# A change to a kernel

A Trainium2 kernel in raw Bass. Each change is traced through the code before it is run; then its result is given, and at the end why.

## The inputs

From the reference program:

~~~python
kernel_name = 'mk_seq_preln_d1_jaxref_r4_d991a8'
_drawn_inputs = setup_inputs
def setup_inputs(seed: int=0):
    np.random.seed(seed)
    _w = jnp.asarray
    def _L0_attn_setup():
        import jax, jax.numpy as jnp
        import numpy as np
        D_MODEL = 256
        N_HEADS = 16
        D_K = D_MODEL // N_HEADS
        THETA = 10000.0
        def _rope(x, pos):
            half = D_K // 2
            inv_freq = THETA ** (-jnp.arange(0, half, dtype=jnp.float32) * 2.0 / D_K)
            ang = pos[:, None].astype(jnp.float32) * inv_freq[None, :]
            cos, sin = (jnp.cos(ang), jnp.sin(ang))
            x1, x2 = (x[..., 0::2], x[..., 1::2])
            r1 = x1 * cos - x2 * sin
            r2 = x1 * sin + x2 * cos
            out = jnp.stack([r1, r2], axis=-1).reshape(x.shape)
            return out
        key = jax.random.key(seed)
        ks = jax.random.split(key, 5)
        b, s = (4, 512)
        sc = 1.0 / np.sqrt(D_MODEL)
        return {'x': jax.random.normal(ks[0], (b, s, D_MODEL), dtype=jnp.float32), 'Wq': jax.random.normal(ks[1], (D_MODEL, D_MODEL), dtype=jnp.float32) * sc, 'Wk': jax.random.normal(ks[2], (D_MODEL, D_MODEL), dtype=jnp.float32) * sc, 'Wv': jax.random.normal(ks[3], (D_MODEL, D_MODEL), dtype=jnp.float32) * sc, 'Wo': jax.random.normal(ks[4], (D_MODEL, D_MODEL), dtype=jnp.float32) * sc}
    _L0_attn_in = _L0_attn_setup()
    def _L0_ffn_setup():
        import jax, jax.numpy as jnp
        import numpy as np
        INT8_MAX = 127.0
        def _absmax_scale(x, axes):
            amax = jnp.max(jnp.abs(x), axis=axes, keepdims=True)
            return jnp.maximum(amax, 1e-12) / INT8_MAX
        key = jax.random.key(seed)
        k1, k2 = jax.random.split(key)
        lhs = jax.random.normal(k1, (4, 2048, 256), dtype=jnp.float32)
        rhs = jax.random.normal(k2, (256, 256), dtype=jnp.float32)
        return {'lhs': lhs, 'rhs': rhs}
    _L0_ffn_in = _L0_ffn_setup()
    _d = {'L0_attn_x': _L0_attn_in['x'], 'L0_attn_Wq': _L0_attn_in['Wq'], 'L0_attn_Wk': _L0_attn_in['Wk'], 'L0_attn_Wv': _L0_attn_in['Wv'], 'L0_attn_Wo': _L0_attn_in['Wo'], 'L0_ffn_rhs': _L0_ffn_in['rhs']}
    _x0 = _d['L0_attn_x']
    _d['L0_attn_x'] = jax.random.normal(jax.random.fold_in(jax.random.key(seed), 1), (8, 1024, 256), dtype=_x0.dtype)
    del _x0
    return _d
def setup_inputs(seed=0):
    import zlib
    import numpy as np
    out = dict(_drawn_inputs(seed))
    spreads = {}
    factors = {}
    for name, (base, spread) in spreads.items():
        noise = np.random.default_rng([zlib.crc32(name.encode()), seed]).standard_normal(out[name].shape)
        drawn = base * np.exp(spread * noise) if base else spread * noise
        out[name] = jnp.asarray(drawn.astype(out[name].dtype))
    for name, factor in factors.items():
        out[name] = (out[name] * factor).astype(out[name].dtype)
    return out
~~~

## The kernel

This version passes the check below. Parts that the changes do not touch are left out, as marked.

~~~python
from contextlib import ExitStack
import numpy as np
import concourse.bass as bass
from concourse import mybir
F32 = mybir.dt.float32
BF16 = mybir.dt.bfloat16
ALU = mybir.AluOpType
ACT = mybir.ActivationFunctionType
AX = mybir.AxisListType
RMAX = bass.bass_isa.ReduceOp.max
P = 128
B, S, D = 8, 1024, 256
HEADS, DK = 16, 16
KH = D // P
SB = S // P
GH = 4
GROUPS = HEADS // GH
HH = P // DK
STACK = 6 * DK
BANK = 512
CHUNKS = S // BANK
EPS = 1e-5
MAGIC = 1.5 * 2.0 ** 23
NEG = -1e38
# ... lines 25 to 33 stand in the diff
DIAGONAL = [n for n, (c, kb) in enumerate(COMBOS) if span(c, kb)[2]]
def max_fills():
    out = []
    for qb in range(SB):
# ... lines 38 to 53 stand in the diff
        return g + 2, range(first, first + FILLS_AT[ci])
# ... lines 55 to 80 stand in the diff
PROLOGUE = [("xt", n) for n in range(4)] + [("qk", n) for n in range(8)] + [("v", n) for n in range(4)]
class Body:
    def __init__(self, b, tail, ahead, used_before):
        self.b, self.tail, self.ahead, self.used_before = b, tail, ahead, used_before
    def side(self, g, ci):
        for kind, n in SIDE.get((g, ci), []):
            if kind in OF_NEXT and not self.ahead or kind in OF_LAST and not self.tail:
                continue
            if kind == "mx" and g == GROUPS - 1 and not self.ahead:
                continue
            yield kind, n
    def order(self):
        return [(g, kind, n) for g in range(GROUPS) for ci in range(NC) for kind, n in self.side(g, ci)]
    def use(self, g, kind, n):
        return self.used_before + self.order().index((g, kind, n))
# ... lines 96 to 101 left out
END_USES = LAST.used_before + len(LAST.order())
def middle(b):
    return Body(b, True, True, PROLOGUE_USES + len(FIRST.order()) + (b - 1) * MID_USES)
def attention_quantised_kernel(nc, x, wqT, wkT, wvT, woT, rhs, cosT, sinT, out):
# ... lines 106 to 108 left out
    q_scratch = nc.dram_tensor("q_scratch", [B, 3, D, S], BF16, kind="Internal").ap()
    k_scratch = nc.dram_tensor("k_scratch", [B, 3, D, S], BF16, kind="Internal").ap()
# ... lines 111 to 113 left out
    with ExitStack() as ctx:
        def sb(name, shape, dt):
            return ctx.enter_context(nc.sbuf_tensor(name, shape, dt))
        def psum(name, shape, dt):
            return ctx.enter_context(nc.psum_tensor(name, shape, dt))
        def sem(name):
            return ctx.enter_context(nc.semaphore(name))
# ... lines 121 to 129 stand in the diff
        ident_b = sb("ident_b", [P, P], BF16)
        mask = sb("mask", [P, GH, P], BF16)
        minus_half = sb("minus_half", [P, SB], F32)
        xt = sb("xt", [P, SB, D], F32)
# ... lines 134 to 138 left out
        raw = [sb(f"raw_{z}", [P, S], F32) for z in "qk"]
        swapped = [sb(f"swapped_{z}", [P, S], F32) for z in "qk"]
        rotated = sb("rotated", [P, BANK], F32)
        parts = [sb(f"parts_{z}", [P, 3, S], BF16) for z in "qk"]
        v_all = sb("v_all", [P, SB, D], F32)
        stack = [[sb(f"stack_{z}{g}", [P, GH, S], BF16) for g in range(GROUPS)] for z in "qk"]
        v_unit = [sb(f"v_unit{n}", [P, SB, GH, 2 * DK], F32) for n in range(2)]
        probs = [sb(f"probs{n}", [P, GH, BANK], F32) for n in range(2)]
        maxima = sb("maxima", [P, 2, SB, GH], F32)
        neg_max = sb("neg_max", [P, SB, GH], F32)
        neg_max_parts = sb("neg_max_parts", [P, SB, GH, 2], BF16)
        max_rows = sb("max_rows", [2 * GH, S], BF16)
# ... lines 151 to 153 left out
        sums = sb("sums", [HH * SB, P], F32)
        recips = sb("recips", [P, S], F32)
        res = sb("res", [P, SB, D], F32)
        stats2 = sb("stats2", [P, 2, 6], F32)
        mean_var2 = sb("mean_var2", [P, 2, 2], F32)
        var_eps2 = sb("var_eps2", [P, 2], F32)
        rstd2 = sb("rstd2", [P, 2], F32)
        xn2 = sb("xn2", [P, 2, D], F32)
# ... lines 162 to 172 stand in the diff
        weights_loaded = sem("weights_loaded")
        tables_loaded = sem("tables_loaded")
        consts_f = sem("consts_f")
        consts_ready = sem("consts_ready")
# ... lines 177 to 191 left out
        max_taken = sem("max_taken")
        neg_max_step = sem("neg_max_step")
        max_rows_placed = sem("max_rows_placed")
        scores_ready = sem("scores_ready")
        exp_done = sem("exp_done")
        diagonal_masked = sem("diagonal_masked")
        values_added = sem("values_added")
# ... lines 199 to 211 left out
        def positive(value):
            return not isinstance(value, int) or value > 0
        block = ctx.enter_context(nc.Block())
        @block.sync
        def _(sp):
            def load_x(n):
                sp.dma_start(xt[:, :, :], x_v[n]).then_inc(x_loaded, 16)
# ... lines 219 to 226 left out
            def load_stack(n, g):
# ... lines 228 to 230 left out
                if positive(GROUPS * (n - 1) + g + 1):
                    sp.wait_ge(scores_ready, STEPS * (GROUPS * (n - 1) + g + 1))
# ... lines 233 to 238 left out
                for i in range(GH):
                    sp.dma_start(stack[0][g][STACK:STACK + 2, i, :], no_max[:, :]).then_inc(stack_loaded[g], 16)
            def move_out(b, g, body=None):
                sp.wait_ge(o_copied, 2 * (GROUPS * b + g + 1))
                sp.sem_inc(passed, 1)
                if body is not None:
                    sp.wait_ge(side_ready, body.use(1, "wo", 3) + 1)
# ... lines 246 to 251 left out
            def load_sums(b, h):
                for n in range(2):
                    sp.wait_ge(o_moved[n], 16 * (GH + 1) * (2 * b + h + 1))
                src = sum_scratch[b, HH * h:HH * (h + 1), :].rearrange("h (n s) -> (h n) s", s=P)
                sp.dma_start(sums[:, :], src).then_inc(sums_loaded, 16)
            def spread_recips(b, h):
                sp.wait_ge(sums_inverted, 2 * b + h + 1)
                dst = rec_scratch[b, HH * h:HH * (h + 1), :].rearrange("h (n s) -> (h n) s", s=P)
                sp.dma_start(dst, sums[:, :]).then_inc(recips_stored, 16)
# ... lines 261 to 268 left out
            def load_residual(n):
                if positive(64 * n):
                    sp.wait_ge(out_stored, 64 * n)
                sp.dma_start(res[:, :, :], x_v[n]).then_inc(res_loaded, 16)
            def store_out(n, j):
                sp.wait_ge(out_ready, 4 * n + j + 1)
                sp.dma_start(out_v[n, :, 2 * j:2 * j + 2, :], res[:, 2 * j:2 * j + 2, :]).then_inc(out_stored, 16)
            def run(body):
# ... lines 277 to 279 left out
                if body.tail:
# ... lines 281 to 286 left out
                    load_residual(b - 1)
                    load_stack(b, 3)
                if body.ahead:
# ... lines 290 to 300 stand in the diff
                if body.ahead:
                    store_parts(b + 1, 0, 1)
# ... lines 303 to 308 stand in the diff
                    swap_pairs(1, 0, body.emptied("qk", 5))
                    swap_pairs(1, 1, body.emptied("qk", 7))
                move_out(b, 2)
            load_x(0)
            for w, src in ((wq, wqT), (wk, wkT), (wv, wvT), (wo, woT), (rhs_f, rhs)):
# ... lines 314 to 317 left out
            for h in range(2):
                for z in range(2):
                    swap_pairs(h, z, PROLOGUE.index(("qk", 4 * h + 2 * z + 1)) + 1)
# ... lines 321 to 332 left out
            for j in range(4):
                store_out(B - 1, j)
            sp.wait_ge(out_stored, 64 * B)
            for z in range(2):
                sp.wait_ge(parts_stored[z], 32 * B)
            for n in range(2):
                sp.wait_ge(o_moved[n], 16 * (GH + 1) * 2 * B)
# ... lines 340 to 359 stand in the diff
                q0, w, diagonal = span(c, kb)
                if ci == 0:
                    pe.wait_ge(v_unit_ready, u + 1)
# ... lines 363 to 369 stand in the diff
                    last = nc.tensor.matmul(o_bank[32 * i:32 * (i + 1), q0 - BANK * c:q0 - BANK * c + w],
                                            v_unit[g % 2][:, kb, i, :], probs[ci % 2][:, i, 0:w],
                                            start=(kb == 0), stop=(kb == 4 * c + 3), skip_group_check=True)
                last.then_inc(values_added, 1)
            def max_scores(b, g, f):
                qb, _, h0, heads, k0, kw, diagonal = FILLS[f]
# ... lines 376 to 384 stand in the diff
                for i in range(heads):
                    last = nc.tensor.matmul(bank[:, i, :], stack[0][g][:, h0 + i, P * qb:P * (qb + 1)],
                                            stack[1][g][:, h0 + i, k0:k0 + kw],
                                            start=not diagonal and i == 0, stop=True, skip_group_check=True)
                last.then_inc(max_scores_ready, 1)
            def side(kind, n, use):
                if positive(use):
                    pe.wait_ge(side_free, use)
                half = side_bank[:, :].rearrange("p (s n) -> p s n", s=2)
                if kind == "xt":
                    for s in range(2):
                        for k in range(KH):
                            last = nc.tensor.transpose(side_bank[:, P * (2 * k + s):P * (2 * k + s + 1)],
                                                       xt[:, 2 * n + s, P * k:P * (k + 1)], ident_f[:, :])
                elif kind == "qk":
                    h, z, c = n // 4, n // 2 % 2, n % 2
                    for k in range(KH):
                        last = nc.tensor.matmul(side_bank[:, :], (wq, wk)[z][:, k, P * h:P * (h + 1)],
                                                xnT[:, k, BANK * c:BANK * (c + 1)], start=(k == 0), stop=(k == KH - 1))
                elif kind == "v":
                    for s in range(2):
                        for k in range(KH):
                            last = nc.tensor.matmul(half[:, s, :], xnT[:, k, P * (2 * n + s):P * (2 * n + s + 1)],
                                                    wv[:, k, :], start=(k == 0), stop=(k == KH - 1))
                elif kind == "mx":
                    for t in range(4):
                        lhs = neg_max_parts[:, 4 * n + t, :, :].rearrange("p h a -> p (h a)")
                        last = nc.tensor.matmul(side_bank[0:2 * GH, P * t:P * (t + 1)], lhs, ident_b[:, :],
                                                start=True, stop=True)
                elif kind == "wo":
                    for s in range(2):
                        for k in range(KH):
                            last = nc.tensor.matmul(half[:, s, :], attn[:, k, P * (2 * n + s):P * (2 * n + s + 1)],
                                                    wo[:, k, :], start=(k == 0), stop=(k == KH - 1))
# ... lines 419 to 425 stand in the diff
                        for k in range(KH):
                            last = nc.tensor.matmul(half[:, s, :], quantT[:, s, k, :], rhs_8[:, k, :],
                                                    start=(k == 0), stop=(k == KH - 1))
                last.then_inc(side_ready, 1)
            def side_wait(kind, n, element, unit):
                if kind == "xt":
                    pe.wait_ge(xn_ready, SB * element + 2 * n + 2)
                elif kind == "mx":
                    pe.wait_ge(neg_max_step, 3 * unit + 3)
                elif kind == "wo":
                    pe.wait_ge(attn_scaled, 2 * (element + 1))
                elif kind == "tq":
                    pe.wait_ge(tail_step, 13 * (4 * element + n + 1))
            def run(body):
                b = body.b
                for g in range(GROUPS):
                    for ci in range(NC):
                        if ci + 1 < NC:
                            nxt = (b, g, ci + 1)
                        elif g + 1 < GROUPS:
                            nxt = (b, g + 1, 0)
                        else:
                            nxt = (b + 1, 0, 0) if body.ahead else None
# ... lines 449 to 470 stand in the diff
            for use, (kind, n) in enumerate(PROLOGUE):
                side_wait(kind, n, 0, 0)
                side(kind, n, use)
            for f in range(NF):
                max_scores(0, 0, f)
            for f in range(EARLY):
                max_scores(0, 1, f)
# ... lines 478 to 485 stand in the diff
            run(LAST)
            for n in range(4):
                for step, kind in enumerate(OF_LAST):
                    side_wait(kind, n, B - 1, 0)
                    side(kind, n, END_USES + 3 * n + step)
        @block.scalar
        def _(act):
# ... lines 493 to 504 stand in the diff
                if positive(NC * u + (NC if c else 4)):
                    act.wait_ge(values_added, NC * u + (NC if c else 4))
                if c == 0:
                    if positive(16 * (GH + 1) * (2 * b + g // 2)):
                        act.wait_ge(o_moved[g % 2], 16 * (GH + 1) * (2 * b + g // 2))
                nc.scalar.activation(o_raw[g % 2][:, BANK * c:BANK * (c + 1)], o_bank[:, :], ACT.Copy)\
                    .then_inc(o_copied, 1)
            def empty(kind, n, use, element, unit):
                act.wait_ge(side_ready, use + 1)
                if kind == "xt":
                    src = side_bank[:, :].rearrange("p (k n) -> p k n", k=KH)
                    nc.scalar.activation(xnT[:, :, 2 * P * n:2 * P * (n + 1)], src, ACT.Copy).then_inc(side_free, 1)
                elif kind == "qk":
                    h, z, c = n // 4, n // 2 % 2, n % 2
                    before = ROPE_HALF * (2 * element + h - 1) + 2 * ROPE_OPS * (z + 1)
                    if not (isinstance(element, int) and element == 0 and h == 0):
                        if positive(before):
                            act.wait_ge(rope_step, before)
                    nc.scalar.activation(raw[z][:, BANK * c:BANK * (c + 1)], side_bank[:, :], ACT.Copy)\
                        .then_inc(side_free, 1)
                elif kind == "v":
                    if positive(GROUPS * element):
                        act.wait_ge(v_unit_ready, GROUPS * element)
                    src = side_bank[:, :].rearrange("p (s n) -> p s n", s=2)
                    nc.scalar.activation(v_all[:, 2 * n:2 * n + 2, :], src, ACT.Copy).then_inc(side_free, 1)
                else:
                    if positive(16 * GH * unit):
                        act.wait_ge(max_rows_placed, 16 * GH * unit)
                    nc.scalar.activation(max_rows[:, BANK * n:BANK * (n + 1)], side_bank[0:2 * GH, :], ACT.Copy)\
                        .then_inc(side_free, 1)
                    if n == 1:
                        act.wait_ge(side_free, use + 1)
                        g = place_group[0]
                        for i in range(GH):
                            act.dma_start(stack[0][g][STACK:STACK + 2, i, :], max_rows[2 * i:2 * i + 2, :])\
                                .then_inc(max_rows_placed, 16)
            place_group = [0]
            def run(body):
                b = body.b
                for g in range(GROUPS):
                    for ci in range(NC):
                        exps(b, g, ci)
                        if ci == 0 and g > 0:
                            copy_o(b, g - 1, 1)
                        elif ci == 0 and body.tail:
# ... lines 550 to 560 stand in the diff
                empty("mx", n, len(PROLOGUE) + n, 0, 0)
            run(FIRST)
            with act.Fori(1, B - 1) as b:
# ... lines 564 to 567 left out
        def _(dve):
            def take_max(b, g, f):
                qb, part, h0, heads, _, kw, _ = FILLS[f]
                n = NF * (GROUPS * b + g) + f
                if f == 0:
# ... lines 573 to 579 stand in the diff
                u = GROUPS * b + g
                dve.wait_ge(max_taken, NF * (u + 1))
                nc.vector.tensor_reduce(neg_max[:, :, :], maxima[:, :, :, :].rearrange("p a q h -> p q h a"),
                                        AX.X, ALU.max, negate=True).then_inc(neg_max_step, 1)
                dve.wait_ge(neg_max_step, 3 * u + 1)
                if positive(16 * GH * u):
                    dve.wait_ge(max_rows_placed, 16 * GH * u)
                nc.vector.tensor_copy(neg_max_parts[:, :, :, 0], neg_max[:, :, :]).then_inc(neg_max_step, 1)
                dve.wait_ge(neg_max_step, 3 * u + 2)
                nc.vector.tensor_tensor(neg_max_parts[:, :, :, 1], neg_max[:, :, :], neg_max_parts[:, :, :, 0],
                                        ALU.subtract).then_inc(neg_max_step, 1)
            def statistics(n, k):
                if k == 0:
                    dve.wait_ge(x_loaded, 16 * (n + 1))
                    if positive(17 * n):
                        dve.wait_ge(norm_step, 17 * n)
                    if positive(SB * n):
                        dve.wait_ge(xn_ready, SB * n)
                for s in range(4 * k, 4 * k + 4):
                    nc.vector.bn_stats(stats[:, s, :], xt[:, s, :]).then_inc(norm_step, 1)
# ... lines 600 to 609 left out
            def normalise(n, k):
                dve.wait_ge(rstd_ready, n + 1)
                for s in range(4 * k, 4 * k + 4):
                    nc.vector.tensor_scalar(xt[:, s, :], xt[:, s, :], mean_var[:, s, 0:1], rstd[:, s:s + 1],
                                            ALU.subtract, ALU.mult).then_inc(xn_ready, 1)
            def invert_sums(b, h):
                dve.wait_ge(sums_loaded, 16 * (2 * b + h + 1))
                nc.vector.reciprocal(sums[:, :], sums[:, :]).then_inc(sums_inverted, 1)
            def scale_attn(b, h):
                dve.wait_ge(recips_loaded, 16 * HH * (2 * b + h + 1))
                for n in range(2):
                    dve.wait_ge(o_moved[n], 16 * (GH + 1) * (2 * b + h + 1))
                nc.vector.tensor_tensor(attn[:, h, :], attn[:, h, :], recips[:, :], ALU.mult).then_inc(attn_scaled, 1)
            half = side_bank[:, :].rearrange("p (s n) -> p s n", s=2)
            def add_attention(n, j, use):
                t = 13 * (4 * n + j)
                dve.wait_ge(side_ready, use + 1)
# ... lines 627 to 630 left out
                dve.wait_ge(side_free, use + 1)
# ... lines 632 to 641 left out
            def quantise(n, j):
                t = 13 * (4 * n + j)
                dve.wait_ge(rstd2_ready, 4 * n + j + 1)
                for s in range(2):
                    nc.vector.tensor_scalar(xn2[:, s, :], res[:, 2 * j + s, :], mean_var2[:, s, 0:1],
                                            rstd2[:, s:s + 1], ALU.subtract, ALU.mult).then_inc(tail_step, 1)
                dve.wait_ge(tail_step, t + 7)
                nc.vector.tensor_reduce(row_amax[:, :], xn2[:, :, :], AX.X, ALU.max, apply_absolute_value=True)\
                    .then_inc(tail_step, 1)
                dve.wait_ge(tail_step, t + 8)
                nc.vector.tensor_scalar(row_scale[:, j, :], row_amax[:, :], 1e-12, 1.0 / 127.0, ALU.max, ALU.mult)\
                    .then_inc(tail_step, 1)
                dve.wait_ge(tail_step, t + 9)
                nc.vector.reciprocal(row_inv[:, :], row_scale[:, j, :]).then_inc(tail_step, 1)
                dve.wait_ge(tail_step, t + 10)
                for s in range(2):
# ... lines 658 to 664 stand in the diff
                nc.vector.tensor_scalar(quantT[:, :, :, :], side_b16, -127.0, None, ALU.max).then_inc(side_free, 1)
            def finish_rows(n, j, use):
                dve.wait_ge(side_ready, use + 1)
                if positive(4 * n + j):
                    dve.wait_ge(out_ready, 4 * n + j)
                for s in range(2):
                    last = nc.vector.scalar_tensor_tensor(out=ff_out[:, s, :], in0=half[:, s, :],
                                                          scalar=row_scale[:, j, s:s + 1], in1=rhs_scale[:, :],
                                                          op0=ALU.mult, op1=ALU.mult)
                last.then_inc(side_free, 1)
                dve.wait_ge(side_free, use + 1)
                rows = res[:, 2 * j:2 * j + 2, :]
                nc.vector.tensor_tensor(rows, rows, ff_out[:, :, :], ALU.add).then_inc(out_ready, 1)
            def run(body):
                b = body.b
                for g in range(GROUPS):
                    for ci in range(NC):
# ... lines 682 to 688 stand in the diff
                            if kind == "wo":
                                add_attention(b - 1, n, use)
                            elif kind == "tq":
                                copy_quantT(use)
                            elif kind == "ff":
                                finish_rows(b - 1, n, use)
                        for kind, n in VECTOR_SIDE.get((g, ci), []):
# ... lines 696 to 698 left out
                                normalise(b + 1, n)
                            elif kind == "sums" and (n == 0 or body.tail):
                                invert_sums(b - n, n)
                            elif kind == "scale" and (n == 0 or body.tail):
# ... lines 703 to 709 stand in the diff
            nc.vector.memset(maxima[:, 1, 0:4, :], NEG).then_inc(presets_ready, 1)
            nc.vector.memset(no_max[:, :], 0.0).then_inc(presets_ready, 1)
            for g in range(GROUPS):
                nc.vector.memset(stack[0][g][STACK:P, :, :], 0.0).then_inc(presets_ready, 1)
# ... lines 714 to 731 stand in the diff
            dve.wait_ge(rhs_step, 6)
            nc.vector.tensor_scalar(rhs_8[:, :, :], rhs_f[:, :, :], 127.0, -127.0, ALU.min, ALU.max)\
                .then_inc(rhs_step, 1)
            dve.wait_ge(presets_ready, 2 + GROUPS)
            for f in range(NF):
# ... lines 737 to 746 left out
            for n in range(4):
                use = END_USES + 3 * n
                add_attention(B - 1, n, use)
                quantise(B - 1, n)
                copy_quantT(use + 1)
                finish_rows(B - 1, n, use + 2)
        @block.gpsimd
        def _(pool):
# ... lines 755 to 763 left out
            def rope(n, h, k):
# ... lines 765 to 783 left out
                elif op == 4:
                    pool.wait_ge(rope_step, t + 4)
                    args = (r, rotated[:, :], parts[z][:, 0, cols], ALU.subtract)
                elif op == 5:
                    args = (parts[z][:, 1, cols], rotated[:, :], parts[z][:, 0, cols], ALU.subtract)
                else:
                    pool.wait_ge(rope_step, t + 6)
                    args = (parts[z][:, 2, cols], r, parts[z][:, 1, cols], ALU.subtract)
                nc.gpsimd.tensor_tensor(*args).then_inc(rope_step, 1)
            def lay_out_values(b, g, emptied):
                u = GROUPS * b + g
                if emptied is not None:
                    pool.wait_ge(side_free, emptied)
                    pool.sem_inc(passed, 1)
                if positive(NC * (u - 1)):
                    pool.wait_ge(values_added, NC * (u - 1))
                pool.sem_inc(passed, 1)
                src = v_all[:, :, GH * DK * g:GH * DK * (g + 1)].rearrange("p k (h d) -> p k h d", d=DK)
# ... lines 802 to 808 stand in the diff
                                        pattern=[[0, GH], [1, P]], channel_multiplier=-1)\
                    .then_inc(diagonal_masked, 1)
            def run(body):
                b = body.b
                for g in range(GROUPS):
                    k = 0
                    for ci in range(NC):
# ... lines 816 to 823 left out
                        for kind, n in body.side(g, ci):
                            if kind == "wo":
                                power2(b - 1, n)
                        if g in ROPE_AT and body.ahead:
# ... lines 828 to 837 left out
            for g in range(GROUPS):
                nc.gpsimd.memset(stack[1][g][STACK:P, :, :], 0.0).then_inc(consts_f, 1)
            pool.wait_ge(consts_f, 6 + GROUPS)
            for g in range(GROUPS):
                nc.gpsimd.memset(stack[1][g][STACK:STACK + 2, :, :], 1.0).then_inc(consts_f, 1)
# ... lines 843 to 847 left out
            nc.gpsimd.affine_select(out=mask[:, :, :], in_=mask[:, :, :], compare_op=ALU.is_ge, fill=NEG, base=0,
                                    pattern=[[0, GH], [-1, P]], channel_multiplier=1).then_inc(consts_f, 1)
            pool.wait_ge(consts_f, 9 + 2 * GROUPS)
# ... lines 851 to 857 stand in the diff
                if h == 0:
                    lay_out_values(0, 0, len(PROLOGUE))
            run(FIRST)
            with pool.Fori(1, B - 1) as b:
# ... lines 862 to 895 left out
~~~

## The check

Each version is built for the chip and then run in the instruction-level simulator with its race detector on. The run must end, and the outputs must be finite and agree with the reference within bounds. A version can fail by a data race, a semaphore race, a deadlock, NaN or inf, wrong values, a read of memory that it has not written, or a refusal by the build. The simulator fills memory that was never written with NaN and refuses most reads of bytes that still belong to an earlier tile.

## Change 1, to the kernel above

~~~diff
--- before.py
+++ after.py
@@ -25,9 +25,11 @@
 THETA = 10000.0
 Q_PARTS = (0, 1, 2, 0, 1, 0)
 K_PARTS = (0, 0, 0, 1, 1, 2)
-COMBOS = [(c, kb) for c in range(CHUNKS) for kb in range(4 * (c + 1))]
+COMBOS = [(0, kb) for kb in range(4)] + [(1, kb) for kb in (0, 4, 1, 5, 2, 6, 3, 7)]
 NC = len(COMBOS)
-STEPS = 2 * NC
+STEPS = GH * NC
+RING = 3
+assert STEPS % RING == 0
 def span(c, kb):
     q0 = max(BANK * c, P * kb)
     return q0, BANK * (c + 1) - q0, P * kb >= BANK * c
@@ -38,16 +40,16 @@
         ranges = [(0, 0, P * (qb + 1))] if qb < 4 else [(0, 0, BANK), (1, BANK, P * (qb + 1) - BANK)]
         for part, k0, kw in ranges:
             per = min(GH, BANK // kw)
-            per = {1: 1, 2: 2, 3: 2, 4: 4}[per] if kw != 3 * P else 1
+            per = 1 if kw >= 3 * P else 2 if kw == 2 * P or qb == 0 else 4
             for h0 in range(0, GH, per):
                 out.append((qb, part, h0, per, k0, kw, k0 + kw == P * (qb + 1)))
     return out
 FILLS = max_fills()
 NF = len(FILLS)
-FILLS_AT = [4, 3, 2, 1, 4, 4, 5, 4, 4, 3, 2, 2]
+FILLS_AT = [4, 3, 2, 1, 4, 4, 5, 3, 4, 2, 5, 2]
 AHEAD = 8
 EARLY = sum(FILLS_AT[AHEAD:])
-assert sum(FILLS_AT) == NF == 38 and len(FILLS_AT) == NC
+assert sum(FILLS_AT) == NF and NF % RING == 0 and len(FILLS_AT) == NC
 def fills_at(g, ci):
     if ci >= AHEAD:
         first = sum(FILLS_AT[AHEAD:ci])
@@ -55,26 +57,26 @@
     first = EARLY + sum(FILLS_AT[:ci])
     return g + 1, range(first, first + FILLS_AT[ci])
 SIDE = {
-    (0, 5): [("xt", 0)], (0, 6): [("xt", 1)], (0, 7): [("xt", 2)], (0, 8): [("mx", 0), ("mx", 1)],
-    (0, 9): [("xt", 3)], (0, 10): [("qk", 0)],
-    (1, 0): [("qk", 1)], (1, 1): [("qk", 2)], (1, 2): [("wo", 0)], (1, 3): [("qk", 3)],
-    (1, 4): [("tq", 0), ("wo", 1)], (1, 5): [("ff", 0)], (1, 6): [("tq", 1), ("wo", 2)],
-    (1, 7): [("ff", 1)], (1, 8): [("mx", 0), ("mx", 1), ("tq", 2)], (1, 9): [("ff", 2), ("wo", 3)],
-    (1, 11): [("tq", 3)],
-    (2, 0): [("ff", 3)], (2, 1): [("qk", 4)], (2, 4): [("qk", 5)], (2, 5): [("qk", 6)], (2, 6): [("qk", 7)],
-    (2, 8): [("mx", 0), ("mx", 1)],
+    (0, 5): [("xt", 0)], (0, 6): [("xt", 1)], (0, 7): [("xt", 2)], (0, 8): [("mx", 0)], (0, 9): [("mx", 1)],
+    (0, 10): [("xt", 3)], (0, 11): [("qk", 0)],
+    (1, 0): [("qk", 1)], (1, 1): [("qk", 2)], (1, 2): [("wo", 0)], (1, 3): [("qk", 3)], (1, 4): [("wo", 1)],
+    (1, 5): [("tq", 0)], (1, 6): [("wo", 2)], (1, 7): [("ff", 0)], (1, 8): [("mx", 0)], (1, 9): [("mx", 1)],
+    (1, 10): [("wo", 3)], (1, 11): [("tq", 1)],
+    (2, 0): [("ff", 1)], (2, 1): [("tq", 2)], (2, 2): [("ff", 2)], (2, 3): [("tq", 3)], (2, 4): [("ff", 3)],
+    (2, 5): [("qk", 4)], (2, 6): [("qk", 5)], (2, 7): [("qk", 6)], (2, 8): [("mx", 0)], (2, 9): [("mx", 1)],
+    (2, 10): [("qk", 7)],
     (3, 0): [("v", 0)], (3, 2): [("v", 1)], (3, 4): [("v", 2)], (3, 6): [("v", 3)],
-    (3, 8): [("mx", 0), ("mx", 1)],
+    (3, 8): [("mx", 0)], (3, 9): [("mx", 1)],
 }
 VECTOR_SIDE = {
     (0, 2): [("stats", 0)], (0, 3): [("stats", 1)], (0, 4): [("norm", 0), ("sums", 1)], (0, 5): [("norm", 1)],
     (0, 8): [("scale", 1)],
-    (1, 3): [("quant", 0)], (1, 5): [("quant", 1)], (1, 7): [("quant", 2)], (1, 10): [("quant", 3)],
-    (2, 4): [("sums", 0)], (2, 8): [("scale", 0)],
+    (1, 3): [("quant", 0)], (1, 5): [("quant", 1)], (1, 7): [("quant", 2)], (1, 11): [("quant", 3)],
+    (2, 5): [("sums", 0)], (2, 10): [("scale", 0)],
 }
 ROPE_OPS = 7
 ROPE_HALF = 4 * ROPE_OPS
-ROPE_AT = {1: [0, 2, 2, 1, 3, 4, 3, 3, 3, 3, 2, 2], 3: [2, 2, 2, 1, 3, 3, 3, 3, 3, 2, 2, 2]}
+ROPE_AT = {1: [0, 1, 2, 1, 4, 3, 3, 3, 4, 2, 3, 2], 3: [3, 2, 2, 1, 3, 3, 3, 2, 3, 2, 3, 1]}
 assert all(sum(v) == ROPE_HALF for v in ROPE_AT.values())
 BY_SCALAR = ("xt", "qk", "v", "mx")
 OF_NEXT, OF_LAST = ("xt", "qk", "v"), ("wo", "tq", "ff")
@@ -121,9 +123,7 @@
         wq, wk, wv, wo = (sb(f"w{c}", [P, KH, D], F32) for c in "qkvo")
         rhs_f = sb("rhs_f", [P, KH, D], F32)
         rhs_8 = sb("rhs_8", [P, KH, D], BF16)
-        rhs_amax = sb("rhs_amax", [P, D], F32)
         rhs_scale = sb("rhs_scale", [P, D], F32)
-        rhs_inv = sb("rhs_inv", [P, D], F32)
         cos_t = sb("cos_t", [P, S], F32)
         sin_t = sb("sin_t", [P, S], F32)
         ident_f = sb("ident_f", [P, P], F32)
@@ -162,11 +162,12 @@
         row_amax = sb("row_amax", [P, 2], F32)
         row_scale = sb("row_scale", [P, 4, 2], F32)
         row_inv = sb("row_inv", [P, 2], F32)
-        quant_8 = sb("quant_8", [P, 2, D], BF16)
+        quant_8 = [sb(f"quant_8_{n}", [P, 2, D], BF16) for n in range(2)]
         quantT = sb("quantT", [P, 2, KH, P], BF16)
         ff_out = sb("ff_out", [P, 2, D], F32)
-        scores = [psum(f"scores{n}", [P, 2, BANK], F32) for n in range(2)]
-        max_bank = [psum(f"max_bank{n}", [P, BANK], F32) for n in range(2)]
+        rhs_amax, rhs_inv = ff_out[:, 0, :], ff_out[:, 1, :]
+        scores = [psum(f"scores{n}", [P, BANK], F32) for n in range(RING)]
+        max_bank = [psum(f"max_bank{n}", [P, BANK], F32) for n in range(RING)]
         o_bank = psum("o_bank", [P, BANK], F32)
         side_bank = psum("side_bank", [P, BANK], F32)
         side_b16 = side_bank[:, 0:BANK // 2].bitcast(BF16).rearrange("p (s k n) -> p s k n", s=2, k=KH)
@@ -290,11 +291,10 @@
                     swap_pairs(0, 0, body.emptied("qk", 1))
                     swap_pairs(0, 1, body.emptied("qk", 3))
                 if body.tail:
-                    for j in range(3):
-                        store_out(b - 1, j)
+                    store_out(b - 1, 0)
                 move_out(b, 0, body if body.tail else None)
                 if body.tail:
-                    store_out(b - 1, 3)
+                    store_out(b - 1, 1)
                 if body.ahead:
                     store_parts(b + 1, 0, 0)
                 move_out(b, 1)
@@ -303,6 +303,9 @@
                 load_sums(b, 0)
                 if body.ahead:
                     load_stack(b + 1, 0)
+                if body.tail:
+                    store_out(b - 1, 2)
+                    store_out(b - 1, 3)
                 spread_recips(b, 0)
                 if body.ahead:
                     load_stack(b + 1, 1)
@@ -340,20 +343,17 @@
             sp.wait_ge(recips_stored, 32 * B)
         @block.tensor
         def _(pe):
-            def score_pair(b, g, ci, pair):
+            def key_scores(b, g, ci, i):
                 u = GROUPS * b + g
-                step = STEPS * u + 2 * ci + pair
-                if ci == 0 and pair == 0:
+                step = GH * ci + i
+                if step == 0:
                     pe.wait_ge(max_rows_placed, 16 * GH * (u + 1))
-                if positive(step - 1):
-                    pe.wait_ge(exp_done, step - 1)
+                if positive(STEPS * u + step - RING + 1):
+                    pe.wait_ge(exp_done, STEPS * u + step - RING + 1)
                 q0, w, _ = span(*COMBOS[ci])
                 kb = COMBOS[ci][1]
-                for j in range(2):
-                    i = 2 * pair + j
-                    last = nc.tensor.matmul(scores[pair][:, j, 0:w], stack[1][g][:, i, P * kb:P * (kb + 1)],
-                                            stack[0][g][:, i, q0:q0 + w], start=True, stop=True)
-                last.then_inc(scores_ready, 1)
+                nc.tensor.matmul(scores[step % RING][:, 0:w], stack[1][g][:, i, P * kb:P * (kb + 1)],
+                                 stack[0][g][:, i, q0:q0 + w], start=True, stop=True).then_inc(scores_ready, 1)
             def values(b, g, ci):
                 u = GROUPS * b + g
                 c, kb = COMBOS[ci]
@@ -363,7 +363,7 @@
                 if kb == 0:
                     if positive(2 * u + c):
                         pe.wait_ge(o_copied, 2 * u + c)
-                pe.wait_ge(exp_done, STEPS * u + 2 * ci + 2)
+                pe.wait_ge(exp_done, STEPS * u + GH * (ci + 1))
                 if diagonal:
                     pe.wait_ge(diagonal_masked, len(DIAGONAL) * u + DIAGONAL.index(ci) + 1)
                 for i in range(GH):
@@ -376,9 +376,9 @@
                 n = NF * (GROUPS * b + g) + f
                 if f == 0:
                     pe.wait_ge(stack_loaded[g], 16 * 16 * (b + 1))
-                if positive(n - 1):
-                    pe.wait_ge(max_taken, n - 1)
-                bank = max_bank[f % 2][:, 0:heads * kw].rearrange("p (h k) -> p h k", h=heads)
+                if positive(n - RING + 1):
+                    pe.wait_ge(max_taken, n - RING + 1)
+                bank = max_bank[f % RING][:, 0:heads * kw].rearrange("p (h k) -> p h k", h=heads)
                 if diagonal:
                     nc.tensor.matmul(bank[:, :, kw - P:kw], ident_b[:, :], mask[:, 0:heads, :],
                                      start=True, stop=False, skip_group_check=True)
@@ -419,7 +419,7 @@
                 elif kind == "tq":
                     for s in range(2):
                         for k in range(KH):
-                            last = nc.tensor.transpose(side_b16[:, s, k, :], quant_8[:, s, P * k:P * (k + 1)],
+                            last = nc.tensor.transpose(side_b16[:, s, k, :], quant_8[n % 2][:, s, P * k:P * (k + 1)],
                                                        ident_b[:, :])
                 else:
                     for s in range(2):
@@ -449,22 +449,18 @@
                         gf, fills = fills_at(g, ci)
                         fills = list(fills) if gf < GROUPS or body.ahead else []
                         bf, gf = (b, gf) if gf < GROUPS else (b + 1, gf - GROUPS)
-                        if nxt is not None:
-                            score_pair(*nxt, 0)
-                        for f in fills[0:1]:
-                            max_scores(bf, gf, f)
-                        if nxt is not None:
-                            score_pair(*nxt, 1)
-                        for f in fills[1:2]:
-                            max_scores(bf, gf, f)
-                        for kind, n in body.side(g, ci):
-                            element = b + 1 if kind in OF_NEXT else b - 1
-                            side_wait(kind, n, element, GROUPS * b + g + 1)
-                            side(kind, n, body.use(g, kind, n))
-                        for f in fills[2:3]:
-                            max_scores(bf, gf, f)
+                        for i in range(GH):
+                            if nxt is not None:
+                                key_scores(*nxt, i)
+                            if i == GH - 1:
+                                for kind, n in body.side(g, ci):
+                                    element = b + 1 if kind in OF_NEXT else b - 1
+                                    side_wait(kind, n, element, GROUPS * b + g + 1)
+                                    side(kind, n, body.use(g, kind, n))
+                            for f in fills[i:i + 1]:
+                                max_scores(bf, gf, f)
                         values(b, g, ci)
-                        for f in fills[3:]:
+                        for f in fills[GH:]:
                             max_scores(bf, gf, f)
             pe.wait_ge(consts_ready, 1)
             pe.wait_ge(weights_loaded, 16 * 5)
@@ -478,8 +474,8 @@
             for n in range(2):
                 side_wait("mx", n, 0, 0)
                 side("mx", n, len(PROLOGUE) + n)
-            score_pair(0, 0, 0, 0)
-            score_pair(0, 0, 0, 1)
+            for i in range(GH):
+                key_scores(0, 0, 0, i)
             run(FIRST)
             with pe.Fori(1, B - 1) as b:
                 run(middle(b))
@@ -493,12 +489,12 @@
             def exps(b, g, ci):
                 u = GROUPS * b + g
                 _, w, _ = span(*COMBOS[ci])
-                for pair in range(2):
-                    act.wait_ge(scores_ready, STEPS * u + 2 * ci + pair + 1)
-                    if pair == 0:
-                        if positive(NC * u + ci - 1):
-                            act.wait_ge(values_added, NC * u + ci - 1)
-                    nc.scalar.activation(probs[ci % 2][:, 2 * pair:2 * pair + 2, 0:w], scores[pair][:, :, 0:w],
+                for i in range(GH):
+                    step = GH * ci + i
+                    act.wait_ge(scores_ready, STEPS * u + step + 1)
+                    if i == 0 and positive(NC * u + ci - 1):
+                        act.wait_ge(values_added, NC * u + ci - 1)
+                    nc.scalar.activation(probs[ci % 2][:, i, 0:w], scores[step % RING][:, 0:w],
                                          ACT.Exp, scale=float(DK) ** -0.5).then_inc(exp_done, 1)
             def copy_o(b, g, c):
                 u = GROUPS * b + g
@@ -550,11 +546,12 @@
                             copy_o(b - 1, GROUPS - 1, 1)
                         if ci == 4:
                             copy_o(b, g, 0)
-                        if ci > 0:
-                            for kind, n in body.side(g, ci - 1):
+                        gs, cs = (g, ci - 1) if ci > 0 else (g - 1, NC - 1)
+                        if gs >= 0:
+                            for kind, n in body.side(gs, cs):
                                 if kind in BY_SCALAR:
-                                    place_group[0] = (g + 1) % GROUPS
-                                    empty(kind, n, body.use(g, kind, n), b + 1, GROUPS * b + g + 1)
+                                    place_group[0] = (gs + 1) % GROUPS
+                                    empty(kind, n, body.use(gs, kind, n), b + 1, GROUPS * b + gs + 1)
             for use, (kind, n) in enumerate(PROLOGUE):
                 empty(kind, n, use, 0, 0)
             for n in range(2):
@@ -573,7 +570,7 @@
                     if positive(3 * (GROUPS * b + g)):
                         dve.wait_ge(neg_max_step, 3 * (GROUPS * b + g))
                 dve.wait_ge(max_scores_ready, n + 1)
-                bank = max_bank[f % 2][:, 0:heads * kw].rearrange("p (h k) -> p h k", h=heads)
+                bank = max_bank[f % RING][:, 0:heads * kw].rearrange("p (h k) -> p h k", h=heads)
                 nc.vector.tensor_reduce(maxima[:, part, qb, h0:h0 + heads], bank, AX.X, ALU.max)\
                     .then_inc(max_taken, 1)
             def negate_max(b, g):
@@ -658,7 +655,7 @@
                     nc.vector.tensor_scalar(xn2[:, s, :], xn2[:, s, :], row_inv[:, s:s + 1], MAGIC,
                                             ALU.mult, ALU.add).then_inc(tail_step, 1)
                 dve.wait_ge(tail_step, t + 12)
-                nc.vector.tensor_scalar(quant_8[:, :, :], xn2[:, :, :], MAGIC, 127.0, ALU.subtract, ALU.min)\
+                nc.vector.tensor_scalar(quant_8[j % 2][:, :, :], xn2[:, :, :], MAGIC, 127.0, ALU.subtract, ALU.min)\
                     .then_inc(tail_step, 1)
             def copy_quantT(use):
                 dve.wait_ge(side_ready, use + 1)
@@ -682,7 +679,7 @@
                         gf, fills = fills_at(g, ci)
                         fills = list(fills) if gf < GROUPS or body.ahead else []
                         bf, gf = (b, gf) if gf < GROUPS else (b + 1, gf - GROUPS)
-                        for f in fills[:2]:
+                        for f in fills[:GH - 1]:
                             take_max(bf, gf, f)
                         for kind, n in body.side(g, ci):
                             use = body.use(g, kind, n)
@@ -703,7 +700,7 @@
                                 scale_attn(b - n, n)
                             elif kind == "quant" and body.tail:
                                 quantise(b - 1, n)
-                        for f in fills[2:]:
+                        for f in fills[GH - 1:]:
                             take_max(bf, gf, f)
                         if ci == AHEAD - 1 and fills:
                             negate_max(bf, gf)
@@ -714,18 +711,18 @@
             statistics(0, 0)
             statistics(0, 1)
             dve.wait_ge(weights_loaded, 16 * 5)
-            nc.vector.tensor_reduce(rhs_amax[:, :], rhs_f[:, :, :].rearrange("p k n -> p n k"), AX.X, ALU.max,
+            nc.vector.tensor_reduce(rhs_amax, rhs_f[:, :, :].rearrange("p k n -> p n k"), AX.X, ALU.max,
                                     apply_absolute_value=True).then_inc(rhs_step, 1)
             normalise(0, 0)
             normalise(0, 1)
             dve.wait_ge(rhs_reduced, 1)
-            nc.vector.tensor_scalar(rhs_scale[:, :], rhs_inv[:, :], 1e-12, 1.0 / 127.0, ALU.max, ALU.mult)\
+            nc.vector.tensor_scalar(rhs_scale[:, :], rhs_inv, 1e-12, 1.0 / 127.0, ALU.max, ALU.mult)\
                 .then_inc(rhs_step, 1)
             dve.wait_ge(rhs_step, 2)
-            nc.vector.reciprocal(rhs_amax[:, :], rhs_scale[:, :]).then_inc(rhs_step, 1)
+            nc.vector.reciprocal(rhs_amax, rhs_scale[:, :]).then_inc(rhs_step, 1)
             dve.wait_ge(rhs_step, 3)
             for k in range(KH):
-                nc.vector.tensor_tensor(rhs_f[:, k, :], rhs_f[:, k, :], rhs_amax[:, :], ALU.mult).then_inc(rhs_step, 1)
+                nc.vector.tensor_tensor(rhs_f[:, k, :], rhs_f[:, k, :], rhs_amax, ALU.mult).then_inc(rhs_step, 1)
             dve.wait_ge(rhs_step, 5)
             nc.vector.tensor_scalar(rhs_f[:, :, :], rhs_f[:, :, :], MAGIC, MAGIC, ALU.add, ALU.subtract)\
                 .then_inc(rhs_step, 1)
@@ -802,7 +799,7 @@
                 nc.gpsimd.tensor_copy(v_unit[g % 2][:, :, :, 0:DK], src).then_inc(v_unit_ready, 1)
             def mask_diagonal(b, g, ci):
                 u = GROUPS * b + g
-                pool.wait_ge(exp_done, STEPS * u + 2 * ci + 2)
+                pool.wait_ge(exp_done, STEPS * u + GH * (ci + 1))
                 pool.sem_inc(passed, 1)
                 block_ = probs[ci % 2][:, :, 0:P]
                 nc.gpsimd.affine_select(out=block_, in_=block_, compare_op=ALU.is_ge, fill=zero, base=0,
@@ -851,7 +848,7 @@
             nc.gpsimd.sem_inc(consts_ready, 1)
             power(0)
             pool.wait_ge(rhs_step, 1)
-            nc.gpsimd.partition_all_reduce(rhs_inv[:, :], rhs_amax[:, :], P, RMAX).then_inc(rhs_reduced, 1)
+            nc.gpsimd.partition_all_reduce(rhs_inv, rhs_amax, P, RMAX).then_inc(rhs_reduced, 1)
             for h in range(2):
                 for k in range(ROPE_HALF):
                     rope(0, h, k)
~~~

### Trace

1. The diff, in order.
 - Constants: chunk 1 visits kb as 0,4,1,5,2,6,3,7; `STEPS = GH * NC` = 48; `RING = 3`.
 - `max_fills` splits differently; `FILLS_AT` is new.
 - `SIDE`, `VECTOR_SIDE`, `ROPE_AT`: side-bank uses, vector jobs and rope operations move.
 - SBUF: `rhs_amax`, `rhs_inv` become halves of `ff_out`; `quant_8` becomes two buffers. PSUM: three `scores` banks and three `max_bank` banks.
 - sync: `store_out` 1, 2, 3 move later.
 - tensor: `key_scores` does one head per step; new waits on `exp_done` and `max_taken`; side work sits at i = 3.
 - scalar: one Exp per head; empties of (g, 11) fall to (g+1, 0).
 - vector: ring index, `quant_8[j % 2]`, split at `GH - 1`, rhs names.
 - gpsimd: the `exp_done` count in `mask_diagonal`, the rhs names.

2. Fill arithmetic. qb 0 gives 2 fills, qb 1 gives 2, qb 2 and 3 give 4 each: 12. qb 4 gives 4+1, qb 5 4+2, qb 6 4+4, qb 7 4+4: 27. NF = 39 = 13·3. `FILLS_AT` sums to 26 for ci 0..7 and 4+2+5+2 = 13 after, so 39 and EARLY = 13. Widest fills: 2·256, 4·128, 1·512 columns, each one bank. Asserts hold. Both `ROPE_AT` lists sum to 28.

3. PSUM: 3 + 3 + 1 + 1 = 8 banks of 2 KiB, which is all there is. SBUF loses two [P, D] fp32 tensors (2 KiB per partition) and gains one BF16 buffer of 1 KiB, so it shrinks.

4. Can a score bank be overwritten before Exp reads it? Step s waits `exp_done >= 48u + s - 2`, so the Exp of step s-3, the same bank, is finished. 48 % 3 = 0 keeps the slot constant across units: step 0 of unit u waits 48u-2, covering step 45 of unit u-1, also slot 0. Max fills: n waits `max_taken >= n - 2`, covering n-3; 39 % 3 = 0 gives the same alignment. Both are closed by the wait lines.

5. Does the new ring deadlock? In iteration ci the tensor queue issues the four heads of ci+1; head 3 needs Exp (ci+1, 0). That Exp waits `values_added >= NC*u + ci`, values 0..ci-1, issued in earlier iterations. Before it the scalar queue runs `copy_o` and the empties of side (ci-1). At ci = 4, `copy_o` needs values 3, already issued. At ci = 0, `copy_o(b, g-1, 1)` follows Exp (g, 0) and needs values (g-1, 11), which themselves need only Exp (g, 0, 0) before them. In the prologue, step 3 waits `exp_done >= 1`, met by `exps(0,0,0)` once `scores_ready` is 1. No cycle.

6. Does the new kb order break the value sums? `start=(kb == 0)` is still first in each chunk and `stop` still falls on kb 3 or 7, last. The Trainium skill's PSUM page says a start clears the bits of the bank in the quadrants written; each head has its own 32-row quadrant, so one start per chunk is right. Chunk 0 is still ci 0..3, so `copy_o` at 4 and `o_copied` hold. `DIAGONAL` becomes 0..3, 5, 7, 9, 11; `DIAGONAL.index(ci)` follows. The loop that calls `mask_diagonal` is left out.

7. Score-mask matmul: diagonal fills start with the mask over `heads` blocks and heads then overwrite or add by bit; non-diagonal fills are all 512 wide with one head. The new splits keep that, with heads 1, 2 or 4 and matching `mask[:, 0:heads, :]`.

8. Side bank. Each use waits `side_free >= use`, and emptiers wait `side_ready >= use + 1`, so uses serialise. Scalar empties side (g, 11) at (g+1, 0); (0, 11) holds qk 0 and is reached. (3, 11) holds nothing, so no empty is lost across bodies. mx 0 and mx 1 are consecutive uses; `place_group` uses `gs + 1`, and the DMA waits `side_free >= use + 1`. Rows are placed at scalar (g, 10), ahead of the tensor wait at (g, 11).

9. Could `quantise(3)` overwrite `quant_8[1]` while tq 1 reads it? Both fall at (1, 11). Vector runs side work first: `copy_quantT` waits `side_ready`, raised by the last transpose of tq 1. Only then does `quantise` run. Quant 2 at (1, 7) follows tq 0 at (1, 5). The next element follows tq 2 and tq 3. In the tail loop the order is strictly sequential. Closed.

10. `quantT`: tq 1 comes after ff 0 in use order, so its `side_ready` count implies ff 0's. `mean_var2` and `tail_step`: wo and quant alternate, 2, 3, 4, 5, 6, 7, 10, 11, so the counts of 13 stay in sequence.

11. rhs aliases: the amax reduce writes `ff_out[:, 0]`, the all-reduce writes `ff_out[:, 1]` after `rhs_step >= 1`; vector reads it after `rhs_reduced`. The reciprocal follows `rhs_step` 2; `rhs_step >= 5` covers the last reads. `finish_rows` writes `ff_out` later on the same vector queue. Both are [P, 256] SBUF operands, legal on both engines.

12. Sync order. `store_out(b-1, 0)` needs ff 0 (1, 7); `move_out(b, 0)` needs wo 3 (1, 10); `store_out` 1 needs ff 1 (2, 0), then `move_out(b, 1)`. `copy_o(b, 2, 0)` at (2, 4) needs only the former. `load_stack(b+1, 0)` must land by tensor (2, 8); it needs rope of half 0, done at gpsimd (1, 11). Stores 2 and 3 need ff 3 at (2, 4); `spread_recips` needs sums inverted at (2, 5), which needs `load_sums`, issued earlier. Scale 0 at (2, 10) comes after. swap (1, 1) needs qk 7, emptied at (2, 11), and the second z begins in group 3 at ci 6. All four stores come before the next `load_residual`. No cycle in the printed lines.

13. Vector against tensor: vector takes three fills before side work, and tensor issues fills 0..2 before side at i = 3. Fill 3 needs fill 0 taken, fill 4 needs fill 1: both in the first three. At (1, 11) quant 3 needs power2 for wo 3 from (1, 10), which depends on nothing later. Closed.

14. Forecast. The riskiest new access is the reuse of a three-deep score bank by `key_scores`, closed by `exp_done >= STEPS * u + step - RING + 1` with STEPS a multiple of 3; next is `quant_8[1]` at (1, 11), closed by the wait in `copy_quantT`. No fault stands in the printed lines; the remaining doubt is the left-out gpsimd loop.

Verdict before the run: it passes the check (chance of passing: 84 in 100).

### Result

The version passed the check.

## Why change 1 passed

A near version deadlocked:

~~~text
DeadlockException: Deadlock detected!
simulate(): machine quiescent with 55 timeline(s) still parked — deadlock:
  core 0 I-10180: parked on SemWait { wait: SyncWait { sync_type: semaphore, id: 128, ant_name: Some("exp_done"), wait_mode: sem_ge_imm, wait_value: Some(40), wait_reg: None }, receive_overhead_ns: 8 }
  core 0 I-1306: parked on SemWait { wait: SyncWait { sync_type: semaphore, id: 112, ant_name: Some("side_free"), wait_mode: sem_ge_imm, wait_value: Some(22), wait_reg: None }, receive_overhead_ns: 29 }
~~~

From that version to this one (the hunks that bear on the fault; 2 others are left out):

~~~diff
--- before.py
+++ after.py
@@ -58,18 +58,19 @@
     return g + 1, range(first, first + FILLS_AT[ci])
 SIDE = {
-    (0, 5): [("xt", 0)], (0, 6): [("xt", 1)], (0, 7): [("xt", 2)], (0, 8): [("mx", 0), ("mx", 1)],
-    (0, 9): [("xt", 3)], (0, 10): [("qk", 0)],
+    (0, 5): [("xt", 0)], (0, 6): [("xt", 1)], (0, 7): [("xt", 2)], (0, 8): [("mx", 0)], (0, 9): [("mx", 1)],
+    (0, 10): [("xt", 3)], (0, 11): [("qk", 0)],
     (1, 0): [("qk", 1)], (1, 1): [("qk", 2)], (1, 2): [("wo", 0)], (1, 3): [("qk", 3)], (1, 4): [("wo", 1)],
-    (1, 5): [("tq", 0)], (1, 6): [("wo", 2)], (1, 7): [("ff", 0)], (1, 8): [("mx", 0), ("mx", 1)],
-    (1, 9): [("wo", 3)], (1, 10): [("tq", 1)], (1, 11): [("ff", 1)],
-    (2, 0): [("tq", 2)], (2, 1): [("ff", 2)], (2, 2): [("qk", 4)], (2, 3): [("tq", 3)], (2, 4): [("ff", 3)],
-    (2, 5): [("qk", 5)], (2, 6): [("qk", 6)], (2, 7): [("qk", 7)], (2, 8): [("mx", 0), ("mx", 1)],
+    (1, 5): [("tq", 0)], (1, 6): [("wo", 2)], (1, 7): [("ff", 0)], (1, 8): [("mx", 0)], (1, 9): [("mx", 1)],
+    (1, 10): [("wo", 3)], (1, 11): [("tq", 1)],
+    (2, 0): [("ff", 1)], (2, 1): [("tq", 2)], (2, 2): [("ff", 2)], (2, 3): [("tq", 3)], (2, 4): [("ff", 3)],
+    (2, 5): [("qk", 4)], (2, 6): [("qk", 5)], (2, 7): [("qk", 6)], (2, 8): [("mx", 0)], (2, 9): [("mx", 1)],
+    (2, 10): [("qk", 7)],
     (3, 0): [("v", 0)], (3, 2): [("v", 1)], (3, 4): [("v", 2)], (3, 6): [("v", 3)],
-    (3, 8): [("mx", 0), ("mx", 1)],
+    (3, 8): [("mx", 0)], (3, 9): [("mx", 1)],
 }
 VECTOR_SIDE = {
     (0, 2): [("stats", 0)], (0, 3): [("stats", 1)], (0, 4): [("norm", 0), ("sums", 1)], (0, 5): [("norm", 1)],
     (0, 8): [("scale", 1)],
-    (1, 3): [("quant", 0)], (1, 5): [("quant", 1)], (1, 7): [("quant", 2)], (1, 10): [("quant", 3)],
+    (1, 3): [("quant", 0)], (1, 5): [("quant", 1)], (1, 7): [("quant", 2)], (1, 11): [("quant", 3)],
     (2, 5): [("sums", 0)], (2, 10): [("scale", 0)],
 }
@@ -452,5 +453,5 @@
                             if nxt is not None:
                                 key_scores(*nxt, i)
-                            if i == 2:
+                            if i == GH - 1:
                                 for kind, n in body.side(g, ci):
                                     element = b + 1 if kind in OF_NEXT else b - 1
@@ -546,9 +547,10 @@
                         if ci == 4:
                             copy_o(b, g, 0)
-                        if ci > 0:
-                            for kind, n in body.side(g, ci - 1):
+                        gs, cs = (g, ci - 1) if ci > 0 else (g - 1, NC - 1)
+                        if gs >= 0:
+                            for kind, n in body.side(gs, cs):
                                 if kind in BY_SCALAR:
-                                    place_group[0] = (g + 1) % GROUPS
-                                    empty(kind, n, body.use(g, kind, n), b + 1, GROUPS * b + g + 1)
+                                    place_group[0] = (gs + 1) % GROUPS
+                                    empty(kind, n, body.use(gs, kind, n), b + 1, GROUPS * b + gs + 1)
             for use, (kind, n) in enumerate(PROLOGUE):
                 empty(kind, n, use, 0, 0)
~~~

The easiest place to break is the circle between the tensor queue, the one side bank and the scalar queue. `exps` handles all four heads of `ci` before scalar empties the side work of `ci - 1`, while the tensor queue does that side work among the heads of `ci`. So a side use that waits for an earlier use at the same position must not hold back a head.

In the near version `(0, 8)` held both mx uses, at `if i == 2:`. The prologue takes uses 0 to 17, and xt 0 to 2 take 18 to 20, so mx 0 is use 21 and mx 1 use 22. mx 1 waits `side_free` 22, as I-1306 is parked. Scalar empties mx 0 only after all heads of `ci` 9, yet the tensor queue issues head 3 after the side work. That makes a cycle. `exp_done` stops at 39; I-10180, parked on 40, is likely `mask_diagonal` for `ci` 9.

`if i == GH - 1:` puts head 3 ahead of the side work. Separately, mx 1 now sits at `(0, 9)`, when `exps` of 9 can already finish. By the printed waits either edit alone breaks this cycle (not run). The rule, in-order queues against these waits, comes from the code; the message gives the two parked waits.

On a chip. No chip run of this version is shown, and a pass in the simulator leaves that open.

The trace in hindsight. The forecast was right. Steps 5 and 8 decided it, but only partly: step 5 cleared the score ring and step 8 said the uses "serialise". Neither traced mx 1's `side_free` wait against head 3 of the next combo, which is the near version's cycle.

Step 5 is false where values (g-1, 11) "need only Exp (g, 0, 0)": `values` also waits `exp_done` for `ci` 11 and `diagonal_masked`, since `ci` 11 is in `DIAGONAL`, and side work and fills precede it on the queue.

Steps 6, 12 and 13 rested partly on left-out lines: the caller of `mask_diagonal`, the caller of `rope`, and `power2`. The pass settles the doubt about the left-out gpsimd loop for the simulator.

To carry over. When side work is placed among the matmuls of the next step, check that no wait in it needs a consumer that first handles a matmul issued after that work, above all where two uses of one bank share a position.
